# A change to a kernel

A Trainium2 kernel in Tile for eight cores. Each change is traced through the code before it is run; then its result is given, and at the end why.

## The inputs

From the reference program:

~~~python
kernel_name = 'mk_conv_attn_hybrid_d2_conv_nchw384_987a26'
~~~

The reference program's inputs, by name, type and shape, before any split over the cores:

~~~text
x: bfloat16 [4, 384, 32, 32]
L0_conv_w_qkv: bfloat16 [384, 1152]
L0_conv_w_proj: bfloat16 [384, 384]
L0_conv_b_proj: bfloat16 [384]
L0_conv_table_q: bfloat16 [8, 225, 48]
L0_conv_table_k: bfloat16 [8, 225, 48]
L0_conv_table_v: bfloat16 [8, 225, 48]
L1_attn_mem: bfloat16 [64, 384]
L1_attn_qkv_w: bfloat16 [384, 1152]
L1_attn_qkv_b: bfloat16 [1152]
L1_attn_proj_w: bfloat16 [384, 384]
L1_attn_proj_b: bfloat16 [384]
L1_ffn_gate_w: bfloat16 [384, 4]
L1_ffn_gate_b: bfloat16 [4]
L1_ffn_w1: bfloat16 [4, 384, 1536]
L1_ffn_b1: bfloat16 [4, 1536]
L1_ffn_w2: bfloat16 [4, 1536, 384]
L1_ffn_b2: bfloat16 [4, 384]
~~~

## The kernel

This version passes the check below. Parts that the changes do not touch are left out, as marked.

~~~python
import numpy as np
import ml_dtypes
from concourse import mybir
import concourse.bass as bass
from concourse.kernels.custom_comms.mesh import tile_mesh_alltoall_device, tile_mesh_allgather_device
BF = mybir.dt.bfloat16
F32 = mybir.dt.float32
ACT = mybir.ActivationFunctionType
ALU = mybir.AluOpType
AX = mybir.AxisListType
SC = float(48 ** -0.5)
GROUPS = [list(range(8))]
def input_shard_spec():
    s = ("core_a", "core_b", "hbm")
    return {
        "L0_conv_table_q": (s, None, None),
        "L0_conv_table_k": (s, None, None),
        "L0_conv_table_v": (s, None, None),
    }
def _consts():
    bf = ml_dtypes.bfloat16
    p = np.arange(128)
    ident = np.eye(128)
    anti = np.eye(128)[::-1]
    perm = (p[:, None] == (p[None, :] % 4) * 32 + p[None, :] // 4).astype(float)
    pos, sid = (p[:, None] % 64) // 2, p[:, None] % 2
    rsel = np.concatenate([(pos == p[None, :] // 4) & (sid == k) for k in range(2)], 1)
    i32s = np.concatenate([(pos == np.arange(32)[None, :]) & (sid == k) for k in range(2)], 1)
    ones = np.ones((128, 128))
    q = p[:, None]
    c = np.arange(192)[None, :]
    band = (c - 64 <= q) & (q - (c - 64) <= 64)
    first = band & (c >= 64)
    mask = np.where(band, 0, -1e30)
    mask0 = np.where(first, 0, -1e30)
    tie = np.broadcast_to((np.arange(4)[None, :] < np.arange(4)[:, None]).reshape(1, 16), (128, 16))
    cb = np.concatenate([ident, anti, rsel, i32s, ones, perm, mask, np.zeros((128, 64)), tie, mask0, mask], 1).astype(bf)
    ch = np.arange(384)
    gt = (ch[None, :] // 12 == np.arange(32)[:, None]).astype(bf)
    return cb, gt
CO = dict(ident=0, anti=128, rsel=256, i32=512, ones=576, perm=704, mask=832, zero=1024, tie=1088, mask0=1104)
NCB = 1104
def kernel(tc, ins, outs):
    nc = tc.nc
    PE, V, A, G = nc.tensor, nc.vector, nc.scalar, nc.gpsimd
# ... lines 46 to 50 left out
    with tc.sbuf_pool(name="sb", bufs=1) as sb, \
            tc.tile_pool(name="dr", bufs=1, space=bass.MemoryType.DRAM) as dr:
        cnt = [0]
        def S(name, shape, dt, off):
            return sb.tile(shape, dt, name=name, offset=off)
        pool = [None]
        def PS(tag="ps", bufs=None):
            cnt[0] += 1
            return pool[0].tile([128, 1024], F32, name=f"ps{cnt[0]}", tag=tag, bufs=bufs)
        psum0 = tc.psum_pool(name="psA", bufs=4)
        pool[0] = psum0.__enter__()
        def mm(o, l, r, start, stop=False):
            return PE.matmul(o, l, r, start=start, stop=stop, skip_group_check=True)
        o = 0
        cb = S("cb", [128, NCB], BF, o); o += NCB * 2
        small = S("small", [128, 16], F32, o); o += 64
        wqkv = S("wqkv", [128, 3, 1152], BF, o); o += 6912
        wpr = S("wpr", [128, 3, 384], BF, o); o += 2304
# ... lines 69 to 79 left out
        OA = o
        qd = S("qd", [128, 4, 1024], BF, o); o += 8192
        kd = S("kd", [128, 4, 1024], BF, o); o += 8192
        t1c = S("t1c", [128, 2, 1024], BF, o); o += 4096
        t2c = S("t2c", [128, 2, 1024], BF, o); o += 4096
        OB = o
        t1 = S("t1", [128, 8, 4, 16, 32], BF, o); o += 32768
        tvxa = S("tvxa", [128, 2, 1536], BF, o); o += 6144
        t2 = S("t2", [128, 8, 4, 5, 128], BF, o); o += 40960
        OC = o
        vv = S("vv", [128, 32, 64], BF, o); o += 4096
        OT = o
        qz = S("qz", [128, 4, 1024], BF, o)
        kz = S("kz", [128, 4, 1024], BF, o + 8192)
        o += 19456
        OP = o
        xn = S("xn", [128, 3, 4, 1024], BF, o)
        sqj = S("sqj", [128, 2, 1024], BF, o + 24576)
        gmat = S("gmat", [128, 7, 128], F32, OB)
        gts = S("gts", [32, 384], BF, OB + 3584)
        o2 = o + 24576 + 4096
        whd = S("whd", [128, 3, 3, 48], BF, o2); o2 += 864 + 32
        traw = S("traw", [128, 6, 48], BF, o2); o2 += 576
        tvr = S("tvr", [128, 2, 48], BF, o2); o2 += 192
        statd = S("statd", [128, 12, 2, 6], F32, o2); o2 += 576
        mv = S("mv", [128, 12, 2], F32, o2); o2 += 96
        st2 = S("st2", [128, 3, 4, 2], F32, o2); o2 += 96
        grs = S("grs", [128, 4, 2], F32, o2); o2 += 32
        gtmp = S("gtmp", [128, 32], F32, o2); o2 += 128
        bcs = S("bcs", [128, 3, 4, 2], F32, o2); o2 += 96
        tkf = S("tkf", [128, 23, 64], BF, o2); o2 += 2944
        tqp = S("tqp", [128, 23, 64], BF, o2); o2 += 2944
        tk4 = S("tk4", [128, 20, 64, 4], BF, o2); o2 += 10240
        tq4 = S("tq4", [128, 20, 64, 4], BF, o2); o2 += 10240
        tkc = S("tkc", [128, 64, 2], BF, o2); o2 += 256
        tqc = S("tqc", [128, 64, 2], BF, o2); o2 += 256
        vn = S("vn", [128, 32, 48], BF, o2); o2 += 3072
        assert o2 <= o + 65536, o2 - o
        o += 65536
        assert o <= 212800, o
        ident = cb[:, CO["ident"]:CO["ident"] + 128]
        anti = cb[:, CO["anti"]:CO["anti"] + 128]
        ones = cb[:, CO["ones"]:CO["ones"] + 128]
        mask = cb[:, CO["mask"]:CO["mask"] + 192]
        def rsel(rows, side):
            return cb[rows, CO["rsel"] + side * 128:CO["rsel"] + side * 128 + 128]
        def i32s(rows, side):
            return cb[rows, CO["i32"] + side * 32:CO["i32"] + side * 32 + 32]
        x = ins["x"]
        tk = ins["L0_conv_table_k"]
        tq = ins["L0_conv_table_q"]
        tv = ins["L0_conv_table_v"]
        wq = ins["L0_conv_w_qkv"]
        nc.scalar.dma_start(out=gts[:], in_=gt_d[:, :])
        for ct in range(3):
            (nc.sync, nc.scalar, nc.sync)[ct].dma_start(out=xn[:, ct, 0, :], in_=x[0, ct * 128:(ct + 1) * 128].rearrange("c h w -> c (h w)"))
        for i, tt in enumerate((tk, tq, tv)):
            nc.scalar.dma_start(out=traw[:, 2 * i, :], in_=tt[0, 0:128, :])
            nc.scalar.dma_start(out=traw[0:97, 2 * i + 1, :], in_=tt[0, 128:225, :])
        nc.gpsimd.dma_start(out=cb[:], in_=cb_d[:, 0:NCB])
        for b in range(1, 4):
            for ct in range(3):
                nc.sync.dma_start(out=xn[:, ct, b, :], in_=x[b, ct * 128:(ct + 1) * 128].rearrange("c h w -> c (h w)"))
        for j in range(3):
            nc.gpsimd.dma_start(out=whd[:, :, j, :],
                                in_=wq[:, bass.ds(pid * 48 + j * 384, 48)].rearrange("(t p) m -> p t m", p=128))
        epsc = small[:, 0:1]
        V.memset(epsc, 1e-5)
        zz = [qz, kz]
        V.memset(tkf[:].rearrange("p a b -> p (a b)"), 0.0)
        G.memset(tqp[:].rearrange("p a b -> p (a b)"), 0.0)
        G.memset(qz[:].rearrange("p a b -> p (a b)"), 0.0)
        G.memset(kz[:].rearrange("p a b -> p (a b)"), 0.0)
        G.memset(vv[:].rearrange("p a b -> p (a b)"), 0.0)
        def rsqrt(y, v, tmp):
            V.tensor_scalar(y.bitcast(mybir.dt.int32), v.bitcast(mybir.dt.int32), -0.5, 1597463007.0,
                            op0=ALU.mult, op1=ALU.add)
            for _ in range(3):
                V.scalar_tensor_tensor(tmp, y, -0.5, y, op0=ALU.mult, op1=ALU.mult)
                V.tensor_tensor(tmp, tmp, v, op=ALU.mult)
                V.scalar_tensor_tensor(y, tmp, 1.5, y, op0=ALU.add, op1=ALU.mult)
        GP = [(0, 0), (0, 1), (1, 0), (1, 1), (1, 2), (2, 1), (2, 2)]
        gps = PS()
        for k, (ci, co) in enumerate(GP):
            mm(gps[:, k * 128:(k + 1) * 128], gts[:, ci * 128:(ci + 1) * 128], gts[:, co * 128:(co + 1) * 128], k % 4 == 0, True)
        A.activation(gmat[:].rearrange("p k n -> p (k n)"), gps[:, 0:896], ACT.Copy, scale=1.0 / 12)
        tps = []
        for i in range(2):
            tp = PS()
            tps.append(tp)
            for rt in range(2):
                for half in range(2):
                    n = 128 if half == 0 else 97
                    c0 = 97 if half == 0 else 0
                    rh = anti if half == 0 else anti[0:97, 31:128]
                    mm(tp[64 * rt:64 * rt + 48, c0:c0 + n], traw[0:n, 2 * i + half, :], rh, half == 0, half == 1)
        for bg in ((0, 1), (2, 3)):
            nb = len(bg)
            bs = slice(bg[0], bg[0] + nb)
            for b in bg:
                for ct in range(3):
                    if ct < 2:
                        i = ct * 4 + b
                        for hh in range(2):
                            V.bn_stats(statd[:, i, hh, :], xn[:, ct, b, hh * 512:(hh + 1) * 512])
                        V.bn_aggr(st2[:, ct, b, :], statd[:, i, :, :])
                    else:
                        A.activation(sqj[:, 0, :], xn[:, ct, b, :], ACT.Identity, scale=1.0 / 1024,
                                     accum_out=st2[:, ct, b, 0:1])
                        A.activation(sqj[:, 1, :], xn[:, ct, b, :], ACT.Square, scale=1.0 / 32,
                                     accum_out=st2[:, ct, b, 1:2])
            s01 = st2[:, 0:2, bs, :]
            gt = gtmp[:, 0:2 * nb].rearrange("p (t b) -> p t b", t=2)
            V.tensor_tensor(gt, s01[:, :, :, 0], s01[:, :, :, 0], op=ALU.mult)
            V.tensor_tensor(s01[:, :, :, 1], s01[:, :, :, 1], gt, op=ALU.add)
            gp = PS()
            for k, (ci, co) in enumerate(GP):
                mm(gp[:, co * 2 * nb:(co + 1) * 2 * nb], gmat[:, k, :], st2[:, ci, bs].rearrange("p b s -> p (b s)"),
                   k == 0, ci == 2 or (ci == 1 and co == 0))
            gv = gp[:, 0:6 * nb].rearrange("p (t b s) -> p t b s", t=3, s=2)
            c3 = lambda k: gtmp[:, 8 + 6 * k:8 + 6 * k + 3 * nb].rearrange("p (t b) -> p t b", t=3)
            m_, v_, y_, t_ = c3(0), c3(1), c3(2), c3(3)
            V.tensor_copy(m_, gv[:, :, :, 0])
            V.tensor_tensor(t_, m_, m_, op=ALU.mult)
            V.scalar_tensor_tensor(v_, gv[:, :, :, 1], 1e-5, t_, op0=ALU.add, op1=ALU.subtract)
            rsqrt(y_, v_, t_)
            bt = bcs[:, :, bs, :]
            V.tensor_copy(bt[:, :, :, 1], y_)
            V.scalar_tensor_tensor(bt[:, :, :, 0], m_, -1.0, y_, op0=ALU.mult, op1=ALU.mult)
            for b in bg:
                for ct in range(3):
                    if ct == 2:
                        A.activation(xn[:, ct, b, :], xn[:, ct, b, :], ACT.Identity, scale=bcs[:, ct, b, 1:2], bias=bcs[:, ct, b, 0:1])
                    else:
                        V.tensor_scalar(
                            xn[:, ct, b, :], xn[:, ct, b, :], bcs[:, ct, b, 1:2], bcs[:, ct, b, 0:1],
                            op0=ALU.mult, op1=ALU.add)
        for i, (dst, sc) in enumerate(((tkf, 1.0), (tqp, SC))):
            tp = tps[i]
            for rt in range(2):
                s = slice(64 * rt, 64 * rt + 48)
                raw = tp[s, 0:225].rearrange("p (a b) -> p a b", b=15)
                d = dst[s, 4:19, rt:63 + rt]
                for (u0, u1, src) in ((24, 39, raw), (0, 24, raw[:, :, 0:1].broadcast_to([48, 15, 24])),
                                      (39, 63, raw[:, :, 14:15].broadcast_to([48, 15, 24]))):
                    if i == 0:
                        V.tensor_copy(d[:, :, u0:u1], src)
                    else:
                        A.activation(d[:, :, u0:u1], src, ACT.Copy, scale=sc)
            d4 = (tk4, tq4)[i][0:112]
            d = dst[0:112]
            cp = V.tensor_copy if i == 0 else A.copy
            for q in range(4):
                cp(d4[:, 4 - q:19 - q, :, q], d[:, 4:19, :])
                G.tensor_copy(d4[:, 0:4 - q, :, q], d[:, 4:5, :].broadcast_to([112, 4 - q, 64]))
                G.tensor_copy(d4[:, 19 - q:20, :, q], d[:, 18:19, :].broadcast_to([112, 1 + q, 64]))
            dc = (tkc, tqc)[i][0:112]
            for side in range(2):
                row = 18 if side == i else 4
                G.tensor_copy(dc[:, :, side], d[:, row, :])
        tp = PS()
        mm(tp[0:97, 0:48], anti[0:97, 31:128], traw[0:97, 5, :], True, True)
        mm(tp[:, 64:112], anti, traw[:, 4, :], False, True)
        V.tensor_copy(tvr[0:97, 0, :], tp[0:97, 0:48])
        V.tensor_copy(tvr[:, 1, :], tp[:, 64:112])
        wf = whd[:].rearrange("p t j m -> p t (j m)")
        for b in range(4):
            for j, dst in ((0, qd), (1, kd)):
                pt = PS()
                for hh in range(2):
                    for ct in range(3):
                        for rt in range(2):
                            mm(pt[64 * rt:64 * rt + 64, hh * 512:(hh + 1) * 512], wf[:, ct, j * 48:j * 48 + 64],
                               xn[:, ct, b, hh * 512:(hh + 1) * 512], ct == 0, ct == 2)
                if j == 0:
                    A.activation(dst[:, b, :], pt[:], ACT.Copy, scale=SC)
                    dv = dst[:, b, :].rearrange("p (n x2) -> p n x2", x2=2)
                    zv = qz[:, b, :].rearrange("p (n x2) -> p n x2", x2=2)
                    for rt in range(2):
                        s = slice(64 * rt, 64 * rt + 48)
                        G.tensor_copy(zv[s, :, rt], dv[s, :, rt])
                else:
                    V.tensor_copy(dst[:, b, :].rearrange("p (t x r) -> p t r x", r=4, x=32),
                                  pt[:].rearrange("p (t r x) -> p t r x", r=4, x=32))
                    dv = dst[:, b, :].rearrange("p (n x2 r) -> p n x2 r", x2=2, r=4)
                    zv = kz[:, b, :].rearrange("p (n x2 r) -> p n x2 r", x2=2, r=4)
                    for rt in range(2):
                        s = slice(64 * rt, 64 * rt + 48)
                        G.tensor_copy(zv[s, :, rt, :], dv[s, :, rt, :])
            pv = PS()
            for t in range(8):
                for ct in range(3):
                    mm(pv[:, t * 48:(t + 1) * 48], xn[:, ct, b, t * 128:(t + 1) * 128], whd[:, ct, 2, :],
                       t == 0 and ct == 0, ct == 2)
            V.tensor_copy(vn[:, b * 8:(b + 1) * 8, :], pv[:, 0:384].rearrange("p (t d) -> p t d", d=48))
        ev = [0.0, 0.0]
        def evac(dst, src, cols=1024):
            cv, ca = cols * 1.06 + 60, cols * 0.83 + 190
            if ev[0] + cv <= ev[1] + ca:
                ev[0] += cv
                V.tensor_copy(dst, src)
            else:
                ev[1] += ca
                A.activation(dst, src, ACT.Copy)
        qza = qz[0:112].rearrange("p b (a r x) -> p a b r x", r=4, x=32)
        kza = kz[0:112].rearrange("p b (t x r) -> p t b r x", r=4, x=32)
        for g in (0, 1, -1, 2, -2):
            for r in range(4):
                for which in range(2):
                    if which == 0 and not -6 <= 4 * g + r <= 9:
                        continue
                    pt = PS()
                    if which == 0:
                        n0, n1 = max(0, g), min(8, 8 + g)
                    else:
                        n0, n1 = max(0, -g), min(8, 8 - g)
                    nn = n1 - n0
                    for pr in range(16):
                        x0 = 2 * pr
                        if which == 0:
                            l = tk4[0:112, 11 - (4 * g + r), 31 - x0:63 - x0, :].rearrange("p x r -> p (x r)")
                            rh = qza[:, n0:n1, :, r, x0:x0 + 2]
                        else:
                            l = tq4[0:112, 4 * g - r + 11, 31 - x0:63 - x0, :].rearrange("p x r -> p (x r)")
                            rh = kza[:, n0:n1, :, r, x0:x0 + 2]
                        mm(pt[:, pr * 64:pr * 64 + nn * 8].rearrange("p (a b x) -> p a b x", b=4, x=2), l, rh, pr % 8 == 0, True)
                    tb = slice(4 * (n0 - g), 4 * (n1 - g)) if which == 0 else slice(4 * n0, 4 * n1)
                    if which == 0:
                        dv = t1[:].rearrange("p t b y x -> p (t b) y x")[:, tb, 4 * g + r + 6, :]
                    else:
                        dv = t2[:].rearrange("p t b g (x r) -> p (t b) g r x", r=4)[:, tb, g + 2, r, :]
                    evac(dv.rearrange("p c (pr x) -> p pr c x", x=2),
                         pt[:].rearrange("p (pr c x) -> p pr c x", pr=16, x=2)[:, :, 0:4 * nn, :], 128 * nn)
        for which in range(2):
            for ph in range(2):
                pt = PS()
                for pp in range(8):
                    x0 = 2 * (ph * 8 + pp)
                    for c in range(2):
                        if which == 0:
                            l = tkc[0:112, 31 - x0:63 - x0, :].rearrange("p x s -> p (x s)")
                            rh = qz[0:112, 2 * c:2 * c + 2].rearrange("p b (y x) -> p (b y) x", x=32)[:, :, x0:x0 + 2]
                        else:
                            l = tqc[0:112, 31 - x0:63 - x0, :].rearrange("p x s -> p (x s)")
                            rh = kz[0:112, 2 * c:2 * c + 2].rearrange("p b (t x r) -> p (b t) (x r)", x=32, r=4)[:, :, 4 * x0:4 * x0 + 8]
                        k2 = 2 if which == 0 else 8
                        mm(pt[64 * c:64 * c + 64, pp * 128:(pp + 1) * 128].rearrange("p (n x) -> p n x", x=k2), l, rh, pp % 4 == 0, True)
                if which == 0:
                    dv = t1c[:].rearrange("p b (y pr x) -> p pr (b y) x", x=2, pr=16)[:, ph * 8:ph * 8 + 8]
                    sv = pt[:].rearrange("p (pr n x) -> p pr n x", pr=8, x=2)
                else:
                    dv = t2c[:].rearrange("p b (t pr x) -> p pr (b t) x", x=8, pr=16)[:, ph * 8:ph * 8 + 8]
                    sv = pt[:].rearrange("p (pr n x) -> p pr n x", pr=8, x=8)
                evac(dv, sv)
        for j in range(4):
            pv = PS()
            mm(pv[:, 0:384], cb[:, CO["perm"]:CO["perm"] + 128], vn[:, j * 8:(j + 1) * 8, :].rearrange("p t d -> p (t d)"), True, True)
            V.tensor_copy(vv[:, j * 8:(j + 1) * 8, 0:48], pv[:, 0:384].rearrange("p (t d) -> p t d", d=48))
        tvf = dr.tile([225, 48], BF, name="tvf")
        nc.sync.dma_start(out=tvf[0:97, :], in_=tvr[0:97, 0, :])
        nc.sync.dma_start(out=tvf[97:225, :], in_=tvr[:, 1, :])
        tvp = dr.tile([21, 63, 48], BF, name="tvp")
        for (r0, rn, s0, bc) in ((3, 15, 0, False), (0, 3, 0, True), (18, 3, 14, True)):
            for (c0, cn, k0, cbc) in ((24, 15, 0, False), (0, 24, 0, True), (39, 24, 14, True)):
                src = bass.AP(tvf[:].tensor, tvf[:].offset + s0 * 720 + k0 * 48, [[0 if bc else 720, rn], [0 if cbc else 48, cn], [1, 48]])
                nc.sync.dma_start(out=tvp[r0:r0 + rn, c0:c0 + cn, :], in_=src)
        half = pid % 2
        bat = pid // 2
        nc.sync.dma_start(out=wqkv[:], in_=ins["L1_attn_qkv_w"].rearrange("(t p) m -> p t m", p=128))
        nc.sync.dma_start(out=wpr[:], in_=ins["L1_attn_proj_w"].rearrange("(t p) m -> p t m", p=128))
        qb = ins["L1_attn_qkv_b"]
        nc.sync.dma_start(out=vbB[:], in_=bass.AP(qb, 768, [[0, 128], [1, 384]]))
        nc.sync.dma_start(out=memt[:], in_=ins["L1_attn_mem"][:, :])
        G.memset(cbias[:], 0.0)
        for rt in range(2):
            for j in range(2):
                nc.sync.dma_start(out=cbias[64 * rt:64 * rt + 48, j * 4:(j + 1) * 4],
                                  in_=bass.AP(qb, j * 384 + rt * 48, [[1, 48], [96, 4], [1, 1]]),
                                  allow_slow_non_contiguous=True)
        nc.sync.dma_start(out=cbias[:, 8:11], in_=bass.AP(ins["L0_conv_b_proj"], 0, [[1, 128], [128, 3], [1, 1]]), allow_slow_non_contiguous=True)
        nc.sync.dma_start(out=cbias[:, 11:14], in_=bass.AP(ins["L1_attn_proj_b"], 0, [[1, 128], [128, 3], [1, 1]]), allow_slow_non_contiguous=True)
        nc.sync.dma_start(out=b1s[:], in_=bass.AP(ins["L1_ffn_b1"], 0, [[1, 128], [128, 48], [1, 1]]), allow_slow_non_contiguous=True)
        nc.sync.dma_start(out=gw[:], in_=ins["L1_ffn_gate_w"].rearrange("(t p) m -> p t m", p=128))
        nc.sync.dma_start(out=gbB[:], in_=bass.AP(ins["L1_ffn_gate_b"], 0, [[0, 128], [1, 4]]))
        nc.sync.dma_start(out=b2s[:], in_=ins["L1_ffn_b2"][:, :])
        nc.gpsimd.dma_start(out=m0[:], in_=cb_d[:, bass.ds(CO["mask0"] + half * 192, 192)])
        G.tensor_copy(cbf[:], cbias[:])
        G.tensor_scalar(cbf[:, 0:4], cbf[:, 0:4], SC, None, op0=ALU.mult)
        G.tensor_copy(b1f[:], b1s[:])
        G.tensor_copy(gwf[:], gw[:])
        P = S("P", [128, 8, 4, 1024], BF, OP)
        tot = S("tot", [128, 4, 1024], BF, OT)
        lo = S("lo", [128, 4, 22, 32], BF, OT + 8192)
        hi = S("hi", [128, 4, 22, 32], BF, OT + 13824)
        t1f = t1[:].rearrange("p t b y x -> p (t b y x)")
        t2f = t2[:].rearrange("p t b g q -> p (t b g q)")
        elist = list(range(-6, 10)) + ["lo", "hi"]
        tvx = {}
        tloc = {}
        for i, e in enumerate(elist):
            if i < 2:
                tvx[e] = tvxa[:, i, :]
                t = -1
            else:
                k = (i - 2) // 2
                if k < 7 and i % 2 == 0:
                    tvx[e] = t1f[:, k * 1536:(k + 1) * 1536]
                    t = (1536 * (k + 1) - 1) // 2048
                else:
                    k = k if k < 7 else 7 + i - 16
                    tvx[e] = t2f[:, k * 1536:(k + 1) * 1536]
                    t = (1536 * (k + 1) - 1) // 2560
            tvx[e] = tvx[e].rearrange("p (x d) -> p x d", d=48)
            tloc.setdefault(t, []).append((i, e))
        tvbase = tvp[:]
        def load_tvx(t):
            for i, e in tloc.get(t, ()):
                if e == "lo":
                    off, ss = 17 * 3024, 0
                elif e == "hi":
                    off, ss = 3 * 3024, 0
                else:
                    off, ss = (10 - e) * 3024, 3024
                src = bass.AP(tvbase.tensor, tvbase.offset + off, [[48, 32], [ss, 4], [1, 1536]])
                nc.sync.dma_start(out=tvx[e].rearrange("p x d -> p (x d)"), in_=src)
        load_tvx(-1)
        BO = (0, 2, 1, 3)
        for t in range(8):
            Pt = P[:, t]
            for hb in range(2):
                sp = [PS(), PS()]
                bank = [sp[b // 2][:, (b % 2) * 512:(b % 2) * 512 + 512] for b in range(4)]
                for b in BO:
                    s = slice(64 * (b // 2), 64 * (b // 2) + 48)
                    mm(bank[b], kd[s, b, t * 128:(t + 1) * 128], qd[s, b, hb * 512:(hb + 1) * 512], True)
                y0, y1 = hb * 16, hb * 16 + 16
                ya, yb = min(max(4 * t - 6, y0), y1), min(max(4 * t + 10, y0), y1)
                al = range(hb * 4, hb * 4 + 4)
                mid = [a for a in al if abs(a - t) <= 2]
                for side, (c0, c1) in enumerate(((y0, ya), (yb, y1))):
                    if c1 > c0:
                        for b in BO:
                            s = slice(64 * (b // 2), 64 * (b // 2) + 64)
                            mm(bank[b][:, (c0 - y0) * 32:(c1 - y0) * 32], rsel(s, side), t1c[s, b % 2, c0 * 32:c1 * 32], False)
                    aa = [a for a in al if (a - t <= -3 if side == 0 else a - t >= 3)]
                    if aa:
                        a0, na = aa[0], len(aa)
                        c0 = (a0 - hb * 4) * 128
                        for b in BO:
                            s = slice(64 * (b // 2), 64 * (b // 2) + 64)
                            mm(bank[b][:, c0:c0 + na * 128].rearrange("p (y x) -> p y x", x=32),
                               t2c[s, b % 2, t * 128:(t + 1) * 128],
                               i32s(s, side).unsqueeze(1).broadcast_to([64, na * 4, 32]), False)
                if mid:
                    for b in range(4):
                        mm(bank[b][:, (ya - y0) * 32:(yb - y0) * 32], ident,
                           t1[:, t, b, ya - 4 * t + 6:yb - 4 * t + 6, :], False)
                    for b in range(4):
                        for a in mid:
                            c1 = (a - hb * 4) * 128
                            mm(bank[b][:, c1:c1 + 128].rearrange("p (r x) -> p r x", r=4), t2[:, t, b, a - t + 2, :],
                               ident.rearrange("p (x r) -> p r x", r=4), False, a == mid[-1])
                for h2 in range(2):
                    A.activation(Pt[:, 2 * h2:2 * h2 + 2, hb * 512:(hb + 1) * 512],
                                 sp[h2][:].rearrange("p (b n) -> p b n", b=2), ACT.Exp)
            if t == 1:
                V.tensor_tensor(tot[:], P[:, 0], P[:, 1], op=ALU.add)
            elif t > 1:
                V.tensor_tensor(tot[:], tot[:], Pt, op=ALU.add)
            Pv = Pt.rearrange("p b (y x) -> p b y x", x=32)
            n, n0 = 4 * t - 6, max(0, 4 * t - 10)
            if n > 0:
                if n0:
                    V.tensor_tensor(lo[:, :, 0:n0, :], lo[:, :, 0:n0, :], Pv[:, :, 0:n0, :], op=ALU.add)
                V.tensor_copy(lo[:, :, n0:n, :], Pv[:, :, n0:n, :])
            n = 4 * t + 10
            if t == 0:
                V.tensor_copy(hi[:], Pv[:, :, 10:32, :])
            elif n < 32:
                V.tensor_tensor(hi[:, :, n - 10:22, :], hi[:, :, n - 10:22, :], Pv[:, :, n:32, :], op=ALU.add)
            load_tvx(t)
        wp2 = S("wp2", [128, 8, 384], BF, OA + 17408)
        xo = t1f[:, 12288:12288 + 1728].rearrange("p (t n) -> p t n", t=3)
        pvr = t2f[:, 16384:18432].rearrange("p (b n) -> p b n", b=4)
        for i in range(2):
            nc.sync.dma_start(out=wp2[64 * i:64 * i + 48, :, :],
                              in_=ins["L0_conv_w_proj"].rearrange("(h d) c -> d h c", d=48))
        for ct in range(3):
            xv = x[bass.ds(bat, 1), ct * 128:(ct + 1) * 128].rearrange("b c h w -> (b c) (h w)")
            nc.sync.dma_start(out=xo[:, ct, 0:512], in_=xv[:, bass.ds(half * 512, 512)])
            nc.sync.dma_start(out=xo[:, ct, 512:576], in_=xv[:, 448:512])
        send = S("send", [128, 8, 288], BF, OA + 8192)
        recv = S("recv", [128, 8, 288], BF, OA + 8192 + 4608)
        pvps = []
        for b2 in range(2):
            pt = PS()
            for bb in range(2):
                b = b2 * 2 + bb
# ... lines 478 to 483 left out
        for r2 in range(2):
            pt = PS()
            for rr in range(2):
                b = r2 * 2 + rr
                for xh in range(2):
                    mm(pt[64 * xh:64 * xh + 64, rr * 512:rr * 512 + 512].rearrange("p (n x) -> p n x", x=16), ones[:, 0:64],
                       tot[:, b, :].rearrange("p (y x) -> p y x", x=32)[:, :, xh * 16:xh * 16 + 16], True, True)
            A.activation(recip[:, 2 * r2:2 * r2 + 2, :].rearrange("p r c -> p (r c)"), pt[:], ACT.Ln)
        A.activation(recip[:], recip[:], ACT.Exp, scale=-1.0)
        for b2 in range(2):
            V.tensor_tensor(pvr[:, 2 * b2:2 * b2 + 2, :], pvps[b2][:].rearrange("p (b n) -> p b n", b=2), recip[:, 2 * b2:2 * b2 + 2, :], op=ALU.mult)
        pb0 = P[:, 0, 0, 0:1]
        tvt = t2f[:, 18432:20480].bitcast(F32).rearrange("p (j n) -> p j n", j=2)[:, :, :]
        for j2 in range(2):
            op = PS()
            for jj in range(2):
                j = j2 * 2 + jj
                ob = op[:, jj * 512:(jj + 1) * 512]
                for xh in range(2):
                    mm(ob[64 * xh:64 * xh + 64, :], cb[:, CO["zero"]:CO["zero"] + 64], P[:, 0, 0, 0:512], True)
                for e in elist:
                    for xq in range(4):
                        for xh in range(2):
# ... lines 507 to 509 left out
                            if e == "lo":
                                mm(oc_[:, :, 0:22], tab, lo[:, :, :, xi], False)
                            elif e == "hi":
                                mm(oc_[:, :, 10:32], tab, hi[:, :, :, xi], False)
                            else:
                                r = e % 4
# ... lines 516 to 534 left out
        def PB():
            cnt[0] += 1
            return pool[0].tile([128, 512], F32, name=f"pb{cnt[0]}", tag="b", bufs=4)
# ... lines 538 to 545 left out
        B0 = [OB + 9216]
        def B(name, shape, dt):
            n = int(np.prod(shape[1:])) * (2 if dt == BF else 4)
            t_ = S(name, shape, dt, B0[0])
            B0[0] += (n + 31) // 32 * 32
            assert B0[0] <= OC, (name, B0[0] - OC)
            return t_
# ... lines 553 to 566 left out
        pt = PS()
# ... lines 568 to 570 left out
        for rt in range(2):
# ... lines 572 to 577 left out
        for ct in range(3):
# ... lines 579 to 583 left out
            for xh in range(2):
                V.scalar_tensor_tensor(
# ... lines 586 to 588 left out
                    op0=ALU.add, op1=ALU.add)
        def ln_stats(xb, xs, tiles, c0):
            n = len(tiles)
            pt = PB()
# ... lines 593 to 606 left out
        for ct in range(3):
# ... lines 608 to 622 left out
        for ct in range(3):
# ... lines 624 to 666 left out
        assert OA + 15360 + 4096 <= OB
        def scores(i):
            sps = [PS(), PS()]
            for h in range(8):
# ... lines 671 to 680 left out
            for q in range(2):
                sv = sps[q][:].rearrange("p (h k) -> p h k", k=256)
                V.tensor_reduce(mx[:, 4 * q:4 * q + 4], sv, axis=AX.X, op=ALU.max, negate=True)
                for hh in range(4):
                    A.activation(pw[:, 4 * q + hh, :], sv[:, hh, :], ACT.Exp, bias=mx[:, 4 * q + hh:4 * q + hh + 1])
        def attend(i):
            pw = pb_[:, i % 2]
            for q in range(2):
# ... lines 689 to 712 left out
        G_ = {}
        def ln2(hf):
            ts = slice(hf * 256, hf * 256 + 256)
            for ct in range(3):
# ... lines 717 to 735 left out
            A.activation(xn2b[:, :, ts], xn2[:, :, ts], ACT.Copy)
        def gate(hf):
            gs = B(f"gs{hf}", [128, 2, 4], F32)
            g2 = B(f"g2{hf}", [128, 2, 4, 4], F32)
# ... lines 740 to 793 left out
        Y = {}
        def ffn(hf, ks):
            ts = slice(hf * 256, hf * 256 + 256)
            if hf not in Y:
# ... lines 798 to 802 left out
            for k0 in ks:
# ... lines 804 to 809 left out
                for q in range(2):
# ... lines 811 to 815 left out
                    for ct in range(3):
                        mm(yt[ct], w2[e][:, ht, ct * 128:(ct + 1) * 128], hw_[:, sl, :], False, e == 3 and ht == 11)
        def finish(hf):
            ts = slice(hf * 256, hf * 256 + 256)
            for ct in range(3):
                V.tensor_tensor(fin[hf][:, ct * 256:(ct + 1) * 256], Y[hf][ct], x2[:, ct, ts], op=ALU.add)
            ev2[hf] = B(f"every{hf}", [128, 8, 768], BF) if hf == 0 else S(f"every{hf}", [128, 8, 768], BF, OP)
            tile_mesh_allgather_device(tc, ev2[hf][:], fin[hf][:], "R P F -> S P R F", replica_groups=GROUPS)
            for R in range(8):
                b, h2 = R // 2, R % 2
                c0 = h2 * 512 + hf * 256
                nc.sync.dma_start(
                    out=out[b].rearrange("(t p) h w -> p t (h w)", p=128)[:, :, c0:c0 + 256],
                    in_=ev2[hf][:, R, :].rearrange("p (t n) -> p t n", t=3))
# ... lines 830 to 849 left out
~~~

## The check

Each version is built for the chip and then run in the instruction-level simulator with its race detector on. The run must end, and the outputs must be finite and agree with the reference within bounds. A version can fail by a data race, a semaphore race, a deadlock, NaN or inf, wrong values, a read of memory that it has not written, or a refusal by the build. The simulator fills memory that was never written with NaN and refuses most reads of bytes that still belong to an earlier tile. Tile gives a tile its slot at its first write; tiles of one tag take their slots in the order in which the code first writes them, while other ready work may be reordered; a deadlock over slots is found when the kernel is built.

## Change 1, to the kernel above

~~~diff
--- before.py
+++ after.py
@@ -98,7 +98,7 @@
         gmat = S("gmat", [128, 7, 128], F32, OB)
         gts = S("gts", [32, 384], BF, OB + 3584)
         o2 = o + 24576 + 4096
-        whd = S("whd", [128, 3, 3, 48], BF, o2); o2 += 864 + 32
+        whd = S("whd", [128, 3, 3, 64], BF, o2); o2 += 1152
         traw = S("traw", [128, 6, 48], BF, o2); o2 += 576
         tvr = S("tvr", [128, 2, 48], BF, o2); o2 += 192
         statd = S("statd", [128, 12, 2, 6], F32, o2); o2 += 576
@@ -114,6 +114,10 @@
         tkc = S("tkc", [128, 64, 2], BF, o2); o2 += 256
         tqc = S("tqc", [128, 64, 2], BF, o2); o2 += 256
         vn = S("vn", [128, 32, 48], BF, o2); o2 += 3072
+        tsq = S("tsq", [128, 4, 48], F32, o2); o2 += 768
+        stat = S("stat", [128, 8], BF, o2); o2 += 32
+        srow = S("srow", [1, 8], F32, o2); o2 += 32
+        flag = S("flag", [1, 8], mybir.dt.int32, o2); o2 += 32
         assert o2 <= o + 65536, o2 - o
         o += 65536
         assert o <= 212800, o
@@ -141,11 +145,12 @@
             for ct in range(3):
                 nc.sync.dma_start(out=xn[:, ct, b, :], in_=x[b, ct * 128:(ct + 1) * 128].rearrange("c h w -> c (h w)"))
         for j in range(3):
-            nc.gpsimd.dma_start(out=whd[:, :, j, :],
+            nc.gpsimd.dma_start(out=whd[:, :, j, 0:48],
                                 in_=wq[:, bass.ds(pid * 48 + j * 384, 48)].rearrange("(t p) m -> p t m", p=128))
         epsc = small[:, 0:1]
         V.memset(epsc, 1e-5)
-        zz = [qz, kz]
+        V.memset(whd[:, :, :, 48:64], 0.0)
+        V.memset(stat[:], 0.0)
         V.memset(tkf[:].rearrange("p a b -> p (a b)"), 0.0)
         G.memset(tqp[:].rearrange("p a b -> p (a b)"), 0.0)
         G.memset(qz[:].rearrange("p a b -> p (a b)"), 0.0)
@@ -242,14 +247,15 @@
         mm(tp[:, 64:112], anti, traw[:, 4, :], False, True)
         V.tensor_copy(tvr[0:97, 0, :], tp[0:97, 0:48])
         V.tensor_copy(tvr[:, 1, :], tp[:, 64:112])
-        wf = whd[:].rearrange("p t j m -> p t (j m)")
+        one48 = small[:, 1:2]
+        V.tensor_tensor(one48, cb[:, 48:49], cb[:, 112:113], op=ALU.add)
         for b in range(4):
             for j, dst in ((0, qd), (1, kd)):
                 pt = PS()
                 for hh in range(2):
                     for ct in range(3):
                         for rt in range(2):
-                            mm(pt[64 * rt:64 * rt + 64, hh * 512:(hh + 1) * 512], wf[:, ct, j * 48:j * 48 + 64],
+                            mm(pt[64 * rt:64 * rt + 64, hh * 512:(hh + 1) * 512], whd[:, ct, j, :],
                                xn[:, ct, b, hh * 512:(hh + 1) * 512], ct == 0, ct == 2)
                 if j == 0:
                     A.activation(dst[:, b, :], pt[:], ACT.Copy, scale=SC)
@@ -259,8 +265,8 @@
                         s = slice(64 * rt, 64 * rt + 48)
                         G.tensor_copy(zv[s, :, rt], dv[s, :, rt])
                 else:
-                    V.tensor_copy(dst[:, b, :].rearrange("p (t x r) -> p t r x", r=4, x=32),
-                                  pt[:].rearrange("p (t r x) -> p t r x", r=4, x=32))
+                    V.tensor_scalar(dst[:, b, :].rearrange("p (t x r) -> p t r x", r=4, x=32),
+                                    pt[:].rearrange("p (t r x) -> p t r x", r=4, x=32), one48, None, op0=ALU.add)
                     dv = dst[:, b, :].rearrange("p (n x2 r) -> p n x2 r", x2=2, r=4)
                     zv = kz[:, b, :].rearrange("p (n x2 r) -> p n x2 r", x2=2, r=4)
                     for rt in range(2):
@@ -269,9 +275,39 @@
             pv = PS()
             for t in range(8):
                 for ct in range(3):
-                    mm(pv[:, t * 48:(t + 1) * 48], xn[:, ct, b, t * 128:(t + 1) * 128], whd[:, ct, 2, :],
+                    mm(pv[:, t * 48:(t + 1) * 48], xn[:, ct, b, t * 128:(t + 1) * 128], whd[:, ct, 2, 0:48],
                        t == 0 and ct == 0, ct == 2)
             V.tensor_copy(vn[:, b * 8:(b + 1) * 8, :], pv[:, 0:384].rearrange("p (t d) -> p t d", d=48))
+        sq = S("sq", [128, 2, 4, 1024], BF, OP)
+        for i, src in enumerate((qd, kd)):
+            for b in range(4):
+                G.tensor_tensor(sq[0:112, i, b, :], src[0:112, b, :], src[0:112, b, :], op=ALU.mult)
+        for n_, h_ in ((128, 0), (97, 1)):
+            tv2 = tsq[0:n_].rearrange("p (i h) d -> p i h d", h=2)[:, :, h_, :]
+            rv2 = traw[0:n_, 0:4].rearrange("p (i h) d -> p i h d", h=2)[:, :, h_, :]
+            V.tensor_tensor(tv2, rv2, rv2, op=ALU.mult)
+            with nc.allow_low_precision(reason="bound with a margin"):
+                V.tensor_reduce(stat[0:n_, 2:6].rearrange("p (i h) -> p i h", h=2)[:, :, h_], tv2, axis=AX.X, op=ALU.add)
+        def bound():
+            pt = PS()
+            for i in range(2):
+                for b in (0, 2, 1, 3):
+                    s = slice(64 * (b // 2), 64 * (b // 2) + 48)
+                    for t in range(8):
+                        c = i * 32 + b * 8 + t
+                        mm(pt[:, c:c + 1], sq[s, i, b, t * 128:(t + 1) * 128], ones[s, 0:1], c == 0, True)
+            V.tensor_reduce(stat[:, 0:2], pt[:, 0:64].rearrange("p (i c) -> p i c", i=2), axis=AX.X, op=ALU.max)
+            pt = PS()
+            for c in range(6):
+                mm(pt[0:1, c * 128:(c + 1) * 128], stat[:, c:c + 1], ident, c % 4 == 0, True)
+            V.tensor_reduce(srow[:, 0:2], pt[0:1, 0:256].rearrange("p (i c) -> p i c", i=2), axis=AX.X, op=ALU.max)
+            V.tensor_reduce(srow[:, 2:4], pt[0:1, 256:768].rearrange("p (i c) -> p i c", i=2), axis=AX.X, op=ALU.max)
+            V.scalar_tensor_tensor(srow[:, 4:5], srow[:, 2:3], 1.0, srow[:, 1:2], op0=ALU.mult, op1=ALU.add)
+            V.tensor_tensor(srow[:, 4:5], srow[:, 4:5], srow[:, 0:1], op=ALU.mult)
+            V.tensor_tensor(srow[:, 5:6], srow[:, 1:2], srow[:, 3:4], op=ALU.mult)
+            V.scalar_tensor_tensor(srow[:, 4:5], srow[:, 5:6], 1.0 / 48, srow[:, 4:5], op0=ALU.mult, op1=ALU.add)
+            V.tensor_scalar(srow[:, 4:5], srow[:, 4:5], 1150.0, None, op0=ALU.is_le)
+            V.tensor_scalar(flag[:, 0:1], srow[:, 4:5], -1.0, 1.0, op0=ALU.mult, op1=ALU.add)
         ev = [0.0, 0.0]
         def evac(dst, src, cols=1024):
             cv, ca = cols * 1.06 + 60, cols * 0.83 + 190
@@ -310,6 +346,7 @@
                         dv = t2[:].rearrange("p t b g (x r) -> p (t b) g r x", r=4)[:, tb, g + 2, r, :]
                     evac(dv.rearrange("p c (pr x) -> p pr c x", x=2),
                          pt[:].rearrange("p (pr c x) -> p pr c x", pr=16, x=2)[:, :, 0:4 * nn, :], 128 * nn)
+        bound()
         for which in range(2):
             for ph in range(2):
                 pt = PS()
@@ -402,43 +439,72 @@
                     off, ss = (10 - e) * 3024, 3024
                 src = bass.AP(tvbase.tensor, tvbase.offset + off, [[48, 32], [ss, 4], [1, 1536]])
                 nc.sync.dma_start(out=tvx[e].rearrange("p x d -> p (x d)"), in_=src)
+        BO = (0, 2, 1, 3)
+        def logits(t, hb):
+            sp = [PS(), PS()]
+            bank = [sp[b // 2][:, (b % 2) * 512:(b % 2) * 512 + 512] for b in range(4)]
+            for b in BO:
+                s = slice(64 * (b // 2), 64 * (b // 2) + 49)
+                mm(bank[b], kd[s, b, t * 128:(t + 1) * 128], qd[s, b, hb * 512:(hb + 1) * 512], True)
+            y0, y1 = hb * 16, hb * 16 + 16
+            ya, yb = min(max(4 * t - 6, y0), y1), min(max(4 * t + 10, y0), y1)
+            al = range(hb * 4, hb * 4 + 4)
+            mid = [a for a in al if abs(a - t) <= 2]
+            for side, (c0, c1) in enumerate(((y0, ya), (yb, y1))):
+                if c1 > c0:
+                    for b in BO:
+                        s = slice(64 * (b // 2), 64 * (b // 2) + 64)
+                        mm(bank[b][:, (c0 - y0) * 32:(c1 - y0) * 32], rsel(s, side), t1c[s, b % 2, c0 * 32:c1 * 32], False)
+                aa = [a for a in al if (a - t <= -3 if side == 0 else a - t >= 3)]
+                if aa:
+                    a0, na = aa[0], len(aa)
+                    c0 = (a0 - hb * 4) * 128
+                    for b in BO:
+                        s = slice(64 * (b // 2), 64 * (b // 2) + 64)
+                        mm(bank[b][:, c0:c0 + na * 128].rearrange("p (y x) -> p y x", x=32),
+                           t2c[s, b % 2, t * 128:(t + 1) * 128],
+                           i32s(s, side).unsqueeze(1).broadcast_to([64, na * 4, 32]), False)
+            if mid:
+                for b in range(4):
+                    mm(bank[b][:, (ya - y0) * 32:(yb - y0) * 32], ident,
+                       t1[:, t, b, ya - 4 * t + 6:yb - 4 * t + 6, :], False)
+                for b in range(4):
+                    for a in mid:
+                        c1 = (a - hb * 4) * 128
+                        mm(bank[b][:, c1:c1 + 128].rearrange("p (r x) -> p r x", r=4), t2[:, t, b, a - t + 2, :],
+                           ident.rearrange("p (x r) -> p r x", r=4), False, a == mid[-1])
+            return sp
+        bad = nc.values_load(flag[0:1, 0:1], min_val=0, max_val=1)
+        with tc.If(bad != 0):
+            mxs = P[:, 0]
+            for t in range(8):
+                for hb in range(2):
+                    sp = logits(t, hb)
+                    for h2 in range(2):
+                        d_ = mxs[:, 2 * h2:2 * h2 + 2, hb * 512:(hb + 1) * 512]
+                        s_ = sp[h2][:].rearrange("p (b n) -> p b n", b=2)
+                        if t == 0:
+                            V.tensor_copy(d_, s_)
+                        else:
+                            V.tensor_tensor(d_, d_, s_, op=ALU.max)
+            mcol = P[:, 1, 0, 0:32]
+            for k in range(4):
+                tpb = PS()[:].bitcast(BF)
+                for c in range(8):
+                    PE.transpose(tpb[:, c * 128:(c + 1) * 128], mxs[:, k, c * 128:(c + 1) * 128], ident)
+                V.tensor_reduce(mcol[:, k * 8:(k + 1) * 8], tpb[:, 0:1024].rearrange("p (c n) -> p c n", c=8),
+                                axis=AX.X, op=ALU.max, negate=True)
+            tpb = PS()[:].bitcast(BF)
+            PE.transpose(tpb[0:32, 0:128], mcol, ident)
+            mrow = P[0:32, 2, 0, 0:128]
+            V.tensor_copy(mrow, tpb[0:32, 0:128])
+            for rt in range(2):
+                nc.sync.dma_start(out=qd[64 * rt + 48:64 * rt + 49, :, :].rearrange("p b (c n) -> p (b c) n", n=128), in_=mrow)
         load_tvx(-1)
-        BO = (0, 2, 1, 3)
         for t in range(8):
             Pt = P[:, t]
             for hb in range(2):
-                sp = [PS(), PS()]
-                bank = [sp[b // 2][:, (b % 2) * 512:(b % 2) * 512 + 512] for b in range(4)]
-                for b in BO:
-                    s = slice(64 * (b // 2), 64 * (b // 2) + 48)
-                    mm(bank[b], kd[s, b, t * 128:(t + 1) * 128], qd[s, b, hb * 512:(hb + 1) * 512], True)
-                y0, y1 = hb * 16, hb * 16 + 16
-                ya, yb = min(max(4 * t - 6, y0), y1), min(max(4 * t + 10, y0), y1)
-                al = range(hb * 4, hb * 4 + 4)
-                mid = [a for a in al if abs(a - t) <= 2]
-                for side, (c0, c1) in enumerate(((y0, ya), (yb, y1))):
-                    if c1 > c0:
-                        for b in BO:
-                            s = slice(64 * (b // 2), 64 * (b // 2) + 64)
-                            mm(bank[b][:, (c0 - y0) * 32:(c1 - y0) * 32], rsel(s, side), t1c[s, b % 2, c0 * 32:c1 * 32], False)
-                    aa = [a for a in al if (a - t <= -3 if side == 0 else a - t >= 3)]
-                    if aa:
-                        a0, na = aa[0], len(aa)
-                        c0 = (a0 - hb * 4) * 128
-                        for b in BO:
-                            s = slice(64 * (b // 2), 64 * (b // 2) + 64)
-                            mm(bank[b][:, c0:c0 + na * 128].rearrange("p (y x) -> p y x", x=32),
-                               t2c[s, b % 2, t * 128:(t + 1) * 128],
-                               i32s(s, side).unsqueeze(1).broadcast_to([64, na * 4, 32]), False)
-                if mid:
-                    for b in range(4):
-                        mm(bank[b][:, (ya - y0) * 32:(yb - y0) * 32], ident,
-                           t1[:, t, b, ya - 4 * t + 6:yb - 4 * t + 6, :], False)
-                    for b in range(4):
-                        for a in mid:
-                            c1 = (a - hb * 4) * 128
-                            mm(bank[b][:, c1:c1 + 128].rearrange("p (r x) -> p r x", r=4), t2[:, t, b, a - t + 2, :],
-                               ident.rearrange("p (x r) -> p r x", r=4), False, a == mid[-1])
+                sp = logits(t, hb)
                 for h2 in range(2):
                     A.activation(Pt[:, 2 * h2:2 * h2 + 2, hb * 512:(hb + 1) * 512],
                                  sp[h2][:].rearrange("p (b n) -> p b n", b=2), ACT.Exp)
~~~

### Trace

1. The hunks, in order.
 - `whd` goes from [128,3,3,48] to [128,3,3,64].
 - New tiles `tsq`, `stat`, `srow` and `flag` go at the end of the OP region.
 - The `whd` DMA fills columns 0:48, and memsets cover columns 48:64 and `stat`. `zz` goes.
 - `one48 = small[:, 1:2]` is built from two identity columns. The q/k projections use all 64 columns. The `kd` evacuation adds `one48`.
 - The v projection slices 0:48.
 - `sq` is placed at OP over `xn`. Pool squares and the table norms in `tsq` and `stat` are added.
 - `bound()` adds two PS tiles, matmuls and a flag. It is called after the t1/t2 loop.
 - `logits()` takes over the old score code with 49 contraction rows.
 - `values_load` and `tc.If` are added. The body uses `P[:, 0..2]`, PS tiles, transposes and a DMA into `qd` rows 48 and 112.
 - `load_tvx(-1)` moves after the If.

2. Space under `assert o2 <= o + 65536`. The start is 24576+4096 = 28672. Adding `whd` 1152 gives 29824. `traw` 576, `tvr` 192, `statd` 576, `mv` 96, `st2` 96, `grs` 32, `gtmp` 128 and `bcs` 96 give 31616. `tkf` and `tqp` 5888, `tk4` and `tq4` 20480, `tkc` and `tqc` 512 and `vn` 3072 give 61568. The new 768+32+32+32 = 864 gives 62432, below 65536. `whd` needs 3*3*64*2 = 1152, which matches its increment.

3. Is every `whd` column written before `whd[:, ct, j, :]` reads it? Columns 0:48 come from the DMAs for j = 0, 1, 2, and 48:64 from `V.memset(whd[:, :, :, 48:64], 0.0)`. The v projection reads `0:48`, so its output stays 48 wide. Output rows 48:64 and 112:128 of `pt` are exact zeros, written by the matmuls.

4. The bias row. `cb[:, 48:49]` is identity column 48 and `cb[:, 112:113]` is column 112, so the sum is 1 at partitions 48 and 112 only. `kd` row 48 becomes 0+1 and `qd` row 48 is 0. With 49 rows the extra product is 0 when the If is not taken. `tensor_scalar` has one PSUM tensor and an fp32 [P,1] scalar, which is legal on VectorE. `kz` copies only 48 rows of each half, so the ones row does not enter the table products.

5. `sq` at OP covers 2*4*1024*2 = 16384 bytes, all inside the 24576 bytes of `xn`. The last `xn` read in the code is the v projection for b=3, before the Pool squares. No later line reads `xn`. `sq[0:112]` is written on both i and all four b, and reads use rows 0:48 and 64:112. Closed by `G.tensor_tensor(sq[0:112, i, b, :], ...)`. GpSimd sees SBUF operands only.

6. Table norms. `traw[0:n_, 0:4]` viewed as (i h) picks indices 2i+h, matching the loads at `2 * i` and `2 * i + 1`. For h=1 only 97 rows are read, the rows loaded. The add into bf16 `stat` is inside `allow_low_precision`. Rows 97:128 of columns 3 and 5 are zero from the memset. `stat` columns 0:2 are written by the max in `bound()` before the second matmul set reads them.

7. The first half of `bound()`: `mm(pt[:, c:c+1], sq[s, i, b, ...], ones[s, 0:1], c == 0, True)`. First trips: i=0, b=0, s = 0:48, c = 0..7. Next b=2, s = 64:112, c = 16..23. Then b=1, s = 0:48, c = 8..15, and b=3, s = 64:112, c = 24..31. For i=1, c runs from 32 to 63 in the same pattern. All 64 columns of fp32 lie in bytes 0:256 of the tile, so one bank, and each output has 128 partitions, so all four quadrants. Accumulate bits: c=0 clears the bank, and each later column is written once and overwrites. The values are right if the writes are ordered.

8. Are those writes ordered? The stationary and moving operands start at partition 0 for b=0, 1 and at 64 for b=2, 3. With 48 rows these are different row tiles. At c=7 to c=16 the PE goes from row tile 0 to row tile 64 while both write the same bank and quadrants. There are seven such changes over the 64 matmuls. The Trainium skill's PSUM page states that different row tiles may not access one PSUM bank at the same time, that software must synchronise them, and that such writes raise the collision error at 4 or more columns and give silently wrong sums at 1 or 2. These have one column each.

9. Does something separate them? Tile gives two TensorE instructions queue order only, which does not suffice across row tiles. Between c=7 and c=16 there is no full-array matmul, no other engine's access and no second PS tile. TensorE completes matmuls in order, but the TensorE page also describes different row groups as running concurrently with starts about 4 ns apart. The writes therefore overlap.

10. Does the kernel already do this? In `logits` the order (0, 2, 1, 3) sends b=0 to `sp[0]` and b=2 to `sp[1]`, so row tile 0 and row tile 64 use separate tiles and banks. `rsel(s, side)` and `i32s` stay on the same half for each bank, and `ident` uses all 128 rows. The t1/t2 products contract 112 rows from 0. The printed old code keeps row tiles apart by bank; `bound()` copies the order but not the bank separation. The finding stands. `scores` is partly left out and does not bear on it.

11. Second half of `bound()`: `stat[:, c:c+1]` and `ident` use 128 rows. c=0..3 lie in bank 0 and 4, 5 in bank 1, with starts at 0 and 4. `srow` 0:2 reads columns 0:256 and 2:4 reads 256:768, all written. Columns 4 and 5 are written before being read. `flag` is 1 minus the comparison, stored as int32.

12. The If. `P` covers the bytes of `flag`, `sq` and `traw`; `values_load` comes before the first write of `P`. `mxs` is copied at t=0 for both hb and both h2 before the max. A transposed chunk of 8*128 bf16 is 2048 bytes, one bank. `mrow` partition k*8+c matches "(b c)" of `qd`. The DMA shapes are [1,32,128] and [32,128]; the passing `cbias` DMAs likewise differ by a unit dim. How the first write of `P` inside a conditional is handled is not shown by the code, so no fault is placed there.

13. Weighing. Space, initialisation, the ones row and the maximum trace clean. The one concrete fault is in `bound()`, unconditional and met before the If: row tiles 0 and 64 write one PSUM bank with nothing between them. The conditional allocation of `P` is a lesser, unproven risk. The forecast is a PSUM bank conflict, reported as a data race.

Verdict before the run: it fails with a data race (chance of passing: 30 in 100).

### Result

The version failed with a data race.

~~~text
concourse.bass_interp.WorkerRaceCondition: Worker process crashed during simulation: 1 (exit code 1), 2 (exit code 1), 3 (exit code 1), 4 (exit code 1), 5 (exit code 1), 6 (exit code 1), 7 (exit code 1), 8 (exit code 1)
Worker 1 raised bass_rust.PsumBankConflict: PSUM bank conflict (core 0): PE WRITE(ps55_1241) and the earlier PE WRITE(ps55_1241) both use PSUM bank 6, partitions 0-31, and nothing orders them: the earlier instruction is PE instruction #1600 and engine PE is only synchronized with PE instructions through #1488. PSUM collision: two Tensor Engine matmuls from different row tiles (stationary operands at SBUF partitions 0 and 64, tiling mode 64x128) write the same PSUM bank quadrant (partitions 0-127 and 0-127) without ordering. The PE array runs different row tiles of one tiling mode concurrently; [cut]
Prior Instruction I-1249 :  PE Matmult out=[dt.float32@ps55_1241_set+7:[[1024, 128], [1, 1]]] in=[dt.bfloat16@cb_109_set+576:[[1104, 48], [1, 1]], dt.bfloat16@sq_580_set+896:[[8192, 48], [1, 128]]] start_tensor_calc=False stop_tensor_calc=True tile_size=(64, 128) tile_position=(0, 0) ldweights=False  layer=timed_kernel
Current Instruction I-1250 :  PE Matmult out=[dt.float32@ps55_1241_set+16:[[1024, 128], [1, 1]]] in=[dt.bfloat16@cb_109_set+71232:[[1104, 48], [1, 1]], dt.bfloat16@sq_580_set+526336:[[8192, 48], [1, 128]]] start_tensor_calc=False stop_tensor_calc=True tile_size=(64, 128) tile_position=(64, 0) ldweights=False  layer=timed_kernel
Prior Instruction Traceback:
File "kernel.py", line 349, in kernel
bound()
File "kernel.py", line 298, in bound
mm(pt[:, c:c + 1], sq[s, i, b, t * 128:(t + 1) * 128], ones[s, 0:1], c == 0, True)
File "kernel.py", line 63, in mm
return PE.matmul(o, l, r, start=start, stop=stop, skip_group_check=True)
~~~

## Trying a fix

Steps 7 to 9 found this. The message's prior write +7 is c=7 from `sq` partition 0; its current write +16 is c=16 from partition 64, both in `ps55_1241`, bank 6. The repair must give each row tile its own bank; the message is cut after "concurrently;".

~~~diff
--- before.py
+++ after.py
@@ -295,7 +295,9 @@
                     s = slice(64 * (b // 2), 64 * (b // 2) + 48)
                     for t in range(8):
-                        c = i * 32 + b * 8 + t
-                        mm(pt[:, c:c + 1], sq[s, i, b, t * 128:(t + 1) * 128], ones[s, 0:1], c == 0, True)
-            V.tensor_reduce(stat[:, 0:2], pt[:, 0:64].rearrange("p (i c) -> p i c", i=2), axis=AX.X, op=ALU.max)
+                        c = (b // 2) * 512 + i * 16 + (b % 2) * 8 + t
+                        mm(pt[:, c:c + 1], sq[s, i, b, t * 128:(t + 1) * 128], ones[s, 0:1], c % 512 == 0, True)
+            for h_, c_ in ((0, 0), (1, 6)):
+                V.tensor_reduce(stat[:, c_:c_ + 2], pt[:, h_ * 512:h_ * 512 + 32].rearrange("p (i c) -> p i c", i=2), axis=AX.X, op=ALU.max)
+            V.tensor_tensor(stat[:, 0:2], stat[:, 0:2], stat[:, 6:8], op=ALU.max)
             pt = PS()
             for c in range(6):
~~~

Batches 0 and 1 write columns 0:32 of one bank, batches 2 and 3 columns 512:544 of the other, so each bank sees one row tile. Each bank's first matmul starts with the clear, and 32 sums per bank make 64. The two maxima merge through the unused `stat` columns 6:8, with no new space. The remaining risk is a fault that this one hid, chiefly around `values_load` and the conditional first write of `P`. Chance of passing: 66 in 100.

The patched version passed the check.

The run confirms the separation by bank under the check; the patched version was not run on a chip. The patch cures the fault: each bank of `pt` is now written by one row tile, and the second bank was already part of the tile. It gives up no overlap of the matmuls and no part of the change, and adds one reduction and one maximum on VectorE. Separate banks were not the only possible repair, as the words before the patch suggest: a wait that orders the matmuls at each change of row tile would also satisfy the rule. The printed lines show no other place to mend.

## Why change 1 failed

The rule comes from the Trainium skill's PSUM page: matmuls in different row tiles may not access one bank and quadrant at the same time, and software must keep them apart. Queue order does not do so. The old score code kept them apart by bank; the new lines in `bound()` had no such protection.

A chip's result could be harmed: the page measured silently wrong sums on trn2 at one or two columns, and these matmuls write one. `flag` could then be wrong (not run).

The trace in hindsight. The forecast was right. Steps 8 and 9 decided it, and they hold. The seven changes recount: three within each i and one between them. Step 10's contrast also holds: in `logits`, b=0 and b=2 land in `sp[0]` and `sp[1]`. Step 12 left open the first write of `P` inside `tc.If`. The patched version keeps those lines and passes, so they build and bring no failure in this check; the result does not show whether the arm was taken. No deciding step rested on left-out lines.

To carry over. When added matmuls contract under 128 rows from different SBUF start partitions, such as 0 and 64, map each row tile's output to its PSUM bank. Two row tiles of one tiling mode that write the same partition quadrants need separate banks, or a wait or an explicit drain between them, even when their columns are disjoint.
